# A change to a kernel

A Trainium2 kernel in raw Bass. Each change is traced through the code before it is run; then its result is given, and at the end why.

## The inputs

From the reference program:

~~~python
kernel_name = 'mk_macaron_d1_jaxref_r8_fc5962'
_drawn_inputs = setup_inputs
def setup_inputs(seed: int=0):
    np.random.seed(seed)
    _w = jnp.asarray
    def _L0_attn_setup():
        import jax, jax.numpy as jnp
        import numpy as np
        B, S, D, H = (2, 256, 128, 16)
        HD = D // H
        MAX_BIAS = 8.0
        def _alibi_bias(T, Sk, dtype):
            slopes = (2.0 ** (-MAX_BIAS / H)) ** jnp.arange(1, H + 1, dtype=dtype)
            qpos = jnp.arange(T)[:, None]
            kpos = jnp.arange(Sk)[None, :]
            rel = -jnp.abs(kpos - qpos).astype(dtype)
            return slopes[:, None, None] * rel[None]
        key = jax.random.key(seed)
        ks = jax.random.split(key, 5)
        sc = 1.0 / np.sqrt(D)
        return {'x': jax.random.normal(ks[0], (B, S, D), jnp.float32), 'Wq': jax.random.normal(ks[1], (D, D), jnp.float32) * sc, 'bq': jnp.zeros((D,), jnp.float32), 'Wk': jax.random.normal(ks[2], (D, D), jnp.float32) * sc, 'bk': jnp.zeros((D,), jnp.float32), 'Wv': jax.random.normal(ks[3], (D, D), jnp.float32) * sc, 'bv': jnp.zeros((D,), jnp.float32), 'Wo': jax.random.normal(ks[4], (D, D), jnp.float32) * sc, 'bo': jnp.zeros((D,), jnp.float32)}
    _L0_attn_in = _L0_attn_setup()
    def _L0_ffn_setup():
        import jax, jax.numpy as jnp
        import numpy as np
        B, T, D, E, TOP_K = (4, 512, 128, 8, 2)
        CAPACITY_FACTOR = 1.5
        key = jax.random.key(seed)
        k1, k2, k3 = jax.random.split(key, 3)
        x = jax.random.normal(k1, (B, T, D), dtype=jnp.float32)
        Wr = jax.random.normal(k2, (E, D), dtype=jnp.float32) * 0.02
        We = jax.random.normal(k3, (E, D, D), dtype=jnp.float32) * 0.02
        return {'x': x, 'Wr': Wr, 'We': We}
    _L0_ffn_in = _L0_ffn_setup()
    _d = {'L0_attn_x': _L0_attn_in['x'], 'L0_attn_Wq': _L0_attn_in['Wq'], 'L0_attn_bq': _L0_attn_in['bq'], 'L0_attn_Wk': _L0_attn_in['Wk'], 'L0_attn_bk': _L0_attn_in['bk'], 'L0_attn_Wv': _L0_attn_in['Wv'], 'L0_attn_bv': _L0_attn_in['bv'], 'L0_attn_Wo': _L0_attn_in['Wo'], 'L0_attn_bo': _L0_attn_in['bo'], 'L0_ffn_Wr': _L0_ffn_in['Wr'], 'L0_ffn_We': _L0_ffn_in['We']}
    _x0 = _d['L0_attn_x']
    _d['L0_attn_x'] = jax.random.normal(jax.random.fold_in(jax.random.key(seed), 1), (16, 512, 128), dtype=_x0.dtype)
    del _x0
    return _d
def setup_inputs(seed=0):
    import zlib
    import numpy as np
    out = dict(_drawn_inputs(seed))
    spreads = {'L0_attn_bq': (0.0, 0.333),
     'L0_attn_bk': (0.0, 0.8),
     'L0_attn_bv': (0.0, 0.1),
     'L0_attn_bo': (0.0, 0.1)}
    factors = {}
    for name, (base, spread) in spreads.items():
        noise = np.random.default_rng([zlib.crc32(name.encode()), seed]).standard_normal(out[name].shape)
        drawn = base * np.exp(spread * noise) if base else spread * noise
        out[name] = jnp.asarray(drawn.astype(out[name].dtype))
    for name, factor in factors.items():
        out[name] = (out[name] * factor).astype(out[name].dtype)
    return out
~~~

## The kernel

This version passes the check below. Parts that the changes do not touch are left out, as marked.

~~~python
from contextlib import ExitStack
import numpy as np
import concourse.bass as bass
from concourse import mybir
F32 = mybir.dt.float32
U32 = mybir.dt.uint32
BF16 = mybir.dt.bfloat16
ALU = mybir.AluOpType
ACT = mybir.ActivationFunctionType
AX = mybir.AxisListType
P = 128
NSEQ, S, D = 16, 512, 128
T = S // P
H, HD = 16, 8
E, TOP_K = 8, 2
# ... lines 16 to 31 left out
GROUPS = H // 4
VW = 32
VS = 16
# ... lines 35 to 42 left out
def after(b, n):
    return not isinstance(b, int) or b > n
class Consts:
    def __init__(self, nc, ctx):
# ... lines 47 to 50 left out
        before = (i[:, None] < i[None, :]).astype(np.float64)
# ... lines 52 to 64 left out
        self.ident = f[:, 0:P]
# ... lines 66 to 71 left out
        at = np.arange(S) % P
# ... lines 73 to 93 left out
def moe_layer(nc, tag, x, consts, Wr, We, x_in=None, out=None, ahead=None):
    with ExitStack() as ctx:
        def sb(name, shape, dt=F32):
            return ctx.enter_context(nc.sbuf_tensor(f"{tag}_{name}", shape, dt))
        def ps(name, shape):
            return ctx.enter_context(nc.psum_tensor(f"{tag}_{name}", shape, F32))
        def sem(name):
            return ctx.enter_context(nc.semaphore(f"{tag}_{name}"))
# ... lines 102 to 108 left out
        hn = sb("hn", [P, T, D])
        hT = [sb(f"hT{i}", [P, S]) for i in range(2)]
        L = sb("L", [P, T, E])
# ... lines 112 to 124 left out
        HE = E // 2
# ... lines 126 to 178 left out
        def _(sp):
            if x_in is not None:
                src = x_in.rearrange("b (t p) d -> p (b t) d", p=P)
                def load(b, u):
                    sp.dma_start(sequence(b), src[:, bass.ds(b * T, T), :]).then_inc(x_loaded[u], DMA)
                load(0, 0)
                for dst, c in consts.loads:
                    sp.dma_start(dst[:], c).then_inc(consts.placed, DMA)
                load(1, 1)
            sp.dma_start(we[:], We.rearrange("e d f -> d e f")).then_inc(w_in, DMA)
            with nc.allow_non_contiguous_dma(reason="the router's 1024 weights, once"):
                sp.dma_start(wrT[:], Wr.rearrange("e d -> d e")).then_inc(w_in, DMA)
            if x_in is not None:
                with sp.Fori(1, NSEQ // 2) as i:
                    for u in range(2):
                        sp.wait_ge(x_loaded[u], i * DMA)
# ... lines 195 to 197 left out
            if out is not None:
                dst = out.rearrange("b (t p) d -> p (b t) d", p=P)
                with sp.Fori(0, NSEQ - 1) as b:
                    sp.wait_ge(part_step, b * (3 * T) + (3 * T + 1))
                    sp.dma_start(dst[:, bass.ds(b * T, T), :], sequence(b)).then_inc(stored, DMA)
                sp.wait_ge(part_step, NSEQ * 3 * T)
                sp.dma_start(dst[:, (NSEQ - 1) * T:NSEQ * T, :], sequence(NSEQ - 1)).then_inc(stored, DMA)
                sp.wait_ge(stored, NSEQ * DMA)
        @block.tensor
        def _(pe):
            def turn_h(b, par):
# ... lines 209 to 211 left out
                for t in range(T):
                    mm = nc.tensor.transpose(hT_ps[:, t * P:(t + 1) * P], hn[:, t, :], consts.ident)
                mm.then_inc(hT_out, 1)
            def logits(b, par):
# ... lines 216 to 218 left out
                for t in range(T):
                    mm = nc.tensor.matmul(route_ps[:, 0, t, :], hT[par][:, t * P:(t + 1) * P], wrT[:],
                                          start=True, stop=True)
                mm.then_inc(logits_out, 1)
            def places(b):
                pe.wait_ge(route_step, b * RT + PICKED)
                nc.tensor.matmul(route_ps[:, 1, :, :], consts.before_b, picks[:], start=True, stop=False)
                for s in range(1, T):
                    mm = nc.tensor.matmul(route_ps[:, 1, s:T, :], consts.ones_b, picks[:, 0:T - s, :],
                                          start=False, stop=(s == T - 1))
                mm.then_inc(places_out, 1)
# ... lines 230 to 234 left out
            def experts_hi(b, par, t):
                if after(b, 0) or t >= 2:
                    pe.wait_ge(scaled_done, b * T + t - 1)
                nc.tensor.matmul(hi_ps[t % 2][:], hT[par][:, t * P:(t + 1) * P], we[:, HE:E, :],
                                 start=True, stop=True).then_inc(hi_out, 1)
            def step(b, par, half, this, next1, next2):
                if next1:
                    turn_h(b + 1, 1 - par)
                if this:
                    experts_lo(b, par, 0)
                    experts_hi(b, par, 0)
                if next1:
                    logits(b + 1, 1 - par)
                if this:
                    for t in (1, 2):
# ... lines 250 to 259 stand in the diff
        @block.scalar
        def _(act):
            def normalise(b, par):
                act.wait_ge(nmr_done, b + 1)
                if after(b, 0):
                    act.wait_ge(hT_out, b)
                for t in range(T):
                    ins = nc.scalar.activation(hn[:, t, :], xt(b, t), ACT.Identity,
                                               bias=nmr[:, t:t + 1], scale=rstd[:, t:t + 1])
                ins.then_inc(hn_done, 1)
            def copy_hT(b, par):
# ... lines 271 to 273 left out
                nc.scalar.activation(hT[par][:], hT_ps[:], ACT.Copy).then_inc(hT_copied, 1)
            def exp_gap(b):
                act.wait_ge(route_step, b * RT + GAP)
                nc.scalar.activation(egap[:], gap[:], ACT.Exp).then_inc(egap_done, 1)
            def scale_products(b, par, t):
# ... lines 279 to 283 left out
                for e in range(HE):
                    ins = nc.scalar.activation(scaled[t % 2][:, e, :], hi_ps[t % 2][:, e, :], ACT.Copy,
                                               scale=gates[par][:, t, HE + e:HE + e + 1])
# ... lines 287 to 305 left out
        def _(pool):
            def take_root(b):
# ... lines 308 to 310 left out
                nc.gpsimd.tensor_tensor(rstd[:], veps[:], consts.half_neg, ALU.pow).then_inc(rstd_done, 1)
            def sum_parts(b, t):
                n = b * T + t
                pool.wait_ge(scaled_done, n + 1)
                nc.gpsimd.tensor_tensor(part2[t % 2][:], scaled[t % 2][:, 0:2, :], scaled[t % 2][:, 2:4, :],
                                        ALU.add).then_inc(part_step, 1)
# ... lines 317 to 321 left out
                nc.gpsimd.tensor_tensor(part1[t % 2][:], part2[t % 2][:, 0, :], part2[t % 2][:, 1, :],
                                        ALU.add).then_inc(part_step, 1)
            def add_parts(b, t):
                pool.wait_ge(part_step, (b * T + t) * 3 + 2)
                pool.wait_ge(acc_step, added(b, t, HE - 1))
                nc.gpsimd.tensor_tensor(xt(b, t), xt(b, t), part1[t % 2][:], ALU.add).then_inc(part_step, 1)
# ... lines 328 to 333 left out
            pool.wait_ge(consts.placed, consts.N_PLACED)
# ... lines 335 to 340 left out
        def _(dve):
# ... lines 342 to 360 left out
            def shift_mean(b):
                dve.wait_ge(rstd_done, b + 1)
                nc.vector.scalar_tensor_tensor(out=nmr[:], in0=mean_var[:, :, 0], scalar=-1.0, in1=rstd[:],
                                               op0=ALU.mult, op1=ALU.mult).then_inc(nmr_done, 1)
# ... lines 365 to 367 left out
            def route(b, par, n):
                done = b * RT
                if n == 0:
                    dve.wait_ge(logits_out, b + 1)
                    nc.vector.tensor_copy(L[:], route_ps[:, 0]).then_inc(route_step, 1)
# ... lines 373 to 392 left out
                elif n == 4:
                    dve.wait_ge(route_step, done + 6)
                    nc.vector.tensor_tensor(picks[:], first[:], second[:], ALU.add).then_inc(route_step, 1)
                elif n == 5:
                    dve.wait_ge(egap_done, b + 1)
                    nc.vector.tensor_scalar(den[:], egap[:], 1.0, 2.0, ALU.add, ALU.mult).then_inc(route_step, 1)
                    nc.vector.tensor_tensor(g2[:], second[:], over_e(egap[:].unsqueeze(2)), ALU.mult).then_inc(
                        route_step, 1)
                elif n == 6:
                    dve.wait_ge(route_step, done + 9)
                    nc.vector.reciprocal(w1[:], den[:])
                    nc.vector.tensor_tensor(g12[:], g2[:], first[:], ALU.add).then_inc(route_step, 1)
                elif n == 7:
                    dve.wait_ge(route_step, done + 10)
                    nc.vector.tensor_tensor(gw[:], g12[:], over_e(w1[:].unsqueeze(2)), ALU.mult).then_inc(
                        route_step, 1)
                elif n == 8:
# ... lines 410 to 413 left out
                    nc.vector.scalar_tensor_tensor(out=gates[par][:], in0=route_ps[:, 1], scalar=float(CAP),
                                                   in1=gw[:], op0=ALU.is_lt, op1=ALU.mult).then_inc(
                        route_step, 1)
            def add_expert(b, par, t, e):
                if e > 0:
                    dve.wait_ge(acc_step, added(b, t, e - 1))
                nc.vector.scalar_tensor_tensor(out=xt(b, t), in0=lo_ps[t][:, e, :],
                                               scalar=gates[par][:, t, e:e + 1], in1=xt(b, t),
                                               op0=ALU.mult, op1=ALU.add).then_inc(acc_step, 1)
# ... lines 423 to 449 left out
            dve.wait_ge(consts.placed, consts.N_PLACED)
            statistics(0, 0, 0)
            aggregate(0)
            add_eps(0)
            shift_mean(0)
            all_steps(dve, step)
# ... lines 456 to 466 stand in the diff
             (2, 8): "normalise0", (2, 9): "normalise1", (2, 10): "normalise2", (3, 0): "normalise3"}
FINISH = {(3, 3): "add_output"}
PV_AFTER = {3: 0, 5: 1, 7: 2, 9: 3}
MAX_UNITS = 11
EXP_UNITS = 10
MASK_UNITS = 4
# ... lines 473 to 481 left out
class AttentionOperands:
    def __init__(self, nc, ctx, consts, Wq, bq, Wk, bk, Wv, bv, Wo, bo):
        def sb(name, shape, dt=F32):
            return ctx.enter_context(nc.sbuf_tensor(f"att_{name}", shape, dt))
        self.nc, self.consts = nc, consts
        self.w = {n: sb(n, [P, D]) for n in ("wq", "wk", "wv", "wo")}
        self.weights = list(zip(self.w.values(), (Wq, Wk, Wv, Wo)))
        self.bq_col, self.bk_col = sb("bq_col", [P, 1]), sb("bk_col", [P, 1])
        self.bv_col, self.bo_rows = sb("bv_col", [P, 1]), sb("bo_rows", [P, D])
# ... lines 491 to 498 left out
    def load(self, eng):
        for dst, src in self.weights:
            eng.dma_start(dst[:], src).then_inc(self.weights_in, DMA)
        bq, bk, bv, bo = self.biases
        eng.dma_start(self.bq_col[:], bq.rearrange("(p a) -> p a", a=1)).then_inc(self.weights_in, DMA)
        eng.dma_start(self.bk_col[:], bk.rearrange("(p a) -> p a", a=1)).then_inc(self.weights_in, DMA)
        eng.dma_start(self.bv_col[:], bv.rearrange("(p a) -> p a", a=1)).then_inc(self.weights_in, DMA)
        eng.dma_start(self.bo_rows[:], bo.partition_broadcast(P)).then_inc(self.weights_in, DMA)
        for i in range(2):
            for ab in range(2):
                r = ab * SIDE
                eng.dma_start(self.q_st[i][r + ALIBI_ROW:r + SIDE], self.consts.q_rows).then_inc(self.rows_in, DMA)
                eng.dma_start(self.k_st[i][r + ALIBI_ROW:r + SIDE], self.consts.k_rows[ab]).then_inc(self.rows_in, DMA)
# ... lines 512 to 519 left out
def attention(nc, x, consts, ops):
    scratch = nc.dram_tensor("qk_parts", [2, 2, len(Q_PARTS), 2, HD, PAIRS, S], BF16, kind="Internal").ap()
    w, q_st, k_st, v = ops.w, ops.q_st, ops.k_st, ops.v
    bq_col, bk_col, bv_col, bo_rows = ops.bq_col, ops.bk_col, ops.bv_col, ops.bo_rows
    with ExitStack() as ctx:
        def sb(name, shape, dt=F32):
            return ctx.enter_context(nc.sbuf_tensor(f"att_{name}", shape, dt))
        def ps(name, shape):
            return ctx.enter_context(nc.psum_tensor(f"att_{name}", shape, F32))
        def sem(name):
            return ctx.enter_context(nc.semaphore(f"att_{name}"))
# ... lines 531 to 536 left out
        hn = sb("hn", [P, T, D])
        hT = both(lambda i: sb(f"hT{i}", [P, S]))
        qk = both(lambda i: sb(f"qk{i}", [P, S]))
        rest = both(lambda i: sb(f"rest{i}", [P, S]))
        parts = both(lambda i: sb(f"parts{i}", [P, 3, S], BF16))
        neg_max = both(lambda i: sb(f"neg_max{i}", [P, 2, 2, PAIRS // 2, T], BF16))
        shift = sb("shift", [T * H // 2, P], BF16)
        probs = both(lambda i: sb(f"probs{i}", [P, EXP_UNITS, S]))
        oT = sb("oT", [P, S])
        rden = sb("rden", [P, T, PAIRS])
        bv_cols = sb("bv_cols", [P, P])
        out_bias = sb("out_bias", [P, D])
# ... lines 549 to 559 stand in the diff
        bn_done, stats_done, eps_added = sem("bn_done"), sem("stats_done"), sem("eps_added")
        rstd_done = sem("rstd_done")
        nmr_done = sem("nmr_done")
# ... lines 563 to 566 left out
        scratch_in = both(lambda i: both(lambda s: sem(f"scratch_in{i}{s}")))
        stack_in = both(lambda i: both(lambda hf: sem(f"stack_in{i}{hf}")))
        shift_in = both(lambda i: both(lambda hf: sem(f"shift_in{i}{hf}")))
# ... lines 570 to 603 stand in the diff
        def sequence(b):
            return x[:, bass.ds(b * (T * D), T * D)].rearrange("p (t d) -> p t d", d=D)
        def all_steps(eng, step):
            for b in range(-3, 2):
                step(b, b % 2, b // 2)
            with eng.Fori(1, NSEQ // 2 - 2) as i:
# ... lines 610 to 615 left out
        def walk(b, par, half, on_max=None, on_exp=None, on_pv=None, on_side=None, on_prepare=None):
            for g in range(GROUPS):
                for n in range(MAX_UNITS):
# ... lines 619 to 628 left out
                    if on_side and n in SIDE_WORK[g] and present(b, SIDE_WORK[g][n]):
                        on_side(b, par, half, SIDE_WORK[g][n])
                    if on_pv and n in PV_AFTER:
                        if g > 0 and there(b):
                            on_pv(b, par, g - 1, PV_AFTER[n])
                        if g == 0 and there(b - 1):
                            on_pv(b - 1, 1 - par, GROUPS - 1, PV_AFTER[n])
        def dve_splits(b, which):
            return isinstance(b, int) and b == 0 and which == "k"
# ... lines 638 to 644 stand in the diff
                ins = ops_of.tensor_scalar(parts[s][:, 0], qk[s][:], 1.0, 1.0, ALU.mult, ALU.mult)
            elif n == 1:
                eng.wait_ge(split_step[s], b * 4 + 1)
                ins = ops_of.tensor_tensor(rest[s][:], qk[s][:], parts[s][:, 0], ALU.subtract)
            elif n == 2:
                eng.wait_ge(split_step[s], b * 4 + 2)
                eng.sem_inc(passed, 1)
                ins = ops_of.tensor_scalar(parts[s][:, 1], rest[s][:], 1.0, 1.0, ALU.mult, ALU.mult)
            else:
                eng.wait_ge(split_step[s], b * 4 + 3)
# ... lines 655 to 657 left out
        def _(sp):
            def store_parts(b, par, half, side):
                for part, terms in enumerate(PART_TERMS[side]):
                    sp.wait_ge(split_step[side], b * 4 + (1, 3, 4)[part])
                    dst = scratch[par, side, terms].rearrange("t u d r s -> (u d r) t s")
                    sp.dma_start(dst, parts[side][:, part].unsqueeze(1).to_broadcast(list(dst.shape))).then_inc(
                        scratch_in[par][side], DMA)
# ... lines 665 to 671 stand in the diff
                    if hf == 0:
                        sp.wait_ge(scratch_in[par][side], half * (SCRATCH_DMAS * DMA) + SCRATCH_DMAS * DMA)
                    for ab in range(2):
# ... lines 675 to 681 stand in the diff
            def step(b, par, half):
                if there(b):
                    place_shift(b, par, half, 1)
# ... lines 685 to 691 left out
                    stack(b + 2, par, half + 1, 1)
            all_steps(sp, step)
        @block.tensor
# ... lines 695 to 736 stand in the diff
                    pe.wait_ge(masked, b * NK + (g + 1) * MASK_UNITS)
# ... lines 738 to 744 stand in the diff
                                          probs[g % 2][:, n, c:c + S - j * P], start=(ab == 0 and j == 0),
                                          stop=(ab == 1 and j == T - 1))
# ... lines 747 to 851 stand in the diff
                t = int(what[-1])
# ... lines 853 to 859 stand in the diff
                walk(b, par, half, None, exponentiate, copy_values, side, normalise)
            act.wait_ge(ops.weights_in, ops.N_WEIGHTS)
            nc.scalar.activation(bq_scaled[:], bq_col[:], ACT.Copy, scale=HD ** -0.5).then_inc(bias_scaled, 1)
            act.wait_ge(bias_scaled, 1)
            all_steps(act, step)
        @block.gpsimd
        def _(pool):
# ... lines 867 to 873 stand in the diff
                    views = [group[:, 8:10, 0:3:2, :].rearrange("p n a c -> p (n a) c")]
                else:
                    views = [group[:, n - 3:n + 1, a, :] for a in ((0,) if n == 3 else (0, 3))]
# ... lines 877 to 879 left out
            def prepare(b, par, half, what):
# ... lines 881 to 883 left out
                elif what == "take_root":
# ... lines 885 to 887 left out
                    nc.gpsimd.tensor_tensor(rstd[:], veps[:], consts.half_neg, ALU.pow).then_inc(rstd_done, 1)
                elif what == "add_bias":
                    pool.wait_ge(hn_done, b * T + T)
                    seq = sequence(b)
                    if not after(b, 0):
                        pool.wait_ge(bias_ready, 1)
# ... lines 894 to 900 stand in the diff
            def step(b, par, half):
                walk(b, par, half, on_exp=mask, on_prepare=prepare)
            pool.wait_ge(ops.weights_in, ops.N_WEIGHTS)
            all_steps(pool, step)
        @block.vector
# ... lines 906 to 917 stand in the diff
                elif what == "statistics":
                    if after(b, 0):
                        dve.wait_ge(nmr_done, b)
# ... lines 921 to 923 left out
                elif what == "aggregate":
# ... lines 925 to 929 left out
                elif what == "add_eps":
                    dve.wait_ge(stats_done, b + 1)
                    if after(b, 0):
                        dve.wait_ge(rstd_done, b)
                    nc.vector.tensor_scalar(veps[:], mean_var[:, :, 1], EPS, 0.0, ALU.add, ALU.add).then_inc(eps_added, 1)
                elif what == "shift_mean":
                    dve.wait_ge(rstd_done, b + 1)
# ... lines 937 to 959 stand in the diff
        x = ctx.enter_context(nc.sbuf_tensor("x", [P, NSEQ * T * D], F32))
        consts = Consts(nc, ctx)
        ops = AttentionOperands(nc, ctx, consts, Wq, bq, Wk, bk, Wv, bv, Wo, bo)
        moe_layer(nc, "moe1", x, consts, Wr, We, x_in=x_in, ahead=ops)
        attention(nc, x, consts, ops)
        moe_layer(nc, "moe2", x, consts, Wr, We, out=out)
_INS = ["L0_attn_x", "L0_attn_Wq", "L0_attn_bq", "L0_attn_Wk", "L0_attn_bk", "L0_attn_Wv", "L0_attn_bv",
        "L0_attn_Wo", "L0_attn_bo", "L0_ffn_Wr", "L0_ffn_We"]
def kernel(**inputs):
# ... lines 969 to 976 left out
    args = [nc.dram_tensor(n, list(a.shape), mybir.dt.from_np(a.dtype), kind="ExternalInput").ap()
            for n, a in arrays.items()]
    args.append(nc.dram_tensor("out", [NSEQ, S, D], F32, kind="ExternalOutput").ap())
# ... lines 980 to 982 left out
~~~

## The check

Each version is built for the chip and then run in the instruction-level simulator with its race detector on. The run must end, and the outputs must be finite and agree with the reference within bounds. A version can fail by a data race, a semaphore race, a deadlock, NaN or inf, wrong values, a read of memory that it has not written, or a refusal by the build. The simulator fills memory that was never written with NaN and refuses most reads of bytes that still belong to an earlier tile. The race detector takes semaphore waits and drains, with what follows from them, as order. Queue order serves between TensorE's matmuls and transposes, except in the row-tile case below; on another engine it does not order a compute instruction's write after an earlier compute instruction's read, whatever the distance. It also counts as data races, when nothing orders them, two engines on one PSUM bank and 32-partition quadrant, reads included; two matmuls from different row tiles of one tiling mode into one bank and quadrant; and two Pool instructions in which different Q7 cores both read or both write the same 16 partitions, the cores being counted from each operand's start partition. A wait on an engine's compute instruction covers its earlier compute instructions. Most reads of SBUF or PSUM bytes last written under another tensor's name are refused, padding included.

## Change 1, to the kernel above

~~~diff
--- before.py
+++ after.py
@@ -250,10 +250,9 @@
                         experts_lo(b, par, t)
                         experts_hi(b, par, t)
                     experts_lo(b, par, 3)
+                    experts_hi(b, par, 3)
                 if next1:
                     places(b + 1)
-                if this:
-                    experts_hi(b, par, 3)
             pe.wait_ge(consts.placed, consts.N_PLACED)
             pe.wait_ge(w_in, 2 * DMA)
             all_steps(pe, step)
@@ -456,11 +455,12 @@
             for e in (2, 3):
                 add_expert(NSEQ - 1, 1, T - 1, e)
 SIDE_WORK = [
-    {2: "project_q", 4: "shift_hi", 8: "project_k"},
-    {1: "turn_o1", 6: "project_v"},
-    {1: "turn_o", 6: "shift_lo", 10: "output"},
-    {1: "turn_o0", 8: "turn_h"},
+    {2: "project_q", 4: "shift_hi", 7: "project_k"},
+    {1: "turn_o1", 5: "project_v"},
+    {1: "turn_o", 5: "shift_lo", 9: "output"},
+    {1: "turn_o0", 7: "turn_h"},
 ]
+DVE_SIDE = ("turn_o0", "turn_o1")
 PREPARE = {(0, 5): "split_q0", (0, 6): "split_q1", (0, 7): "split_q2", (0, 8): "split_q3",
            (0, 10): "split_k0", (1, 0): "split_k1", (1, 1): "split_k2", (1, 2): "split_k3", (2, 5): "add_bias"}
 NORMALISE = {(2, 0): "statistics", (2, 1): "aggregate", (2, 2): "add_eps", (2, 3): "take_root", (2, 7): "shift_mean",
@@ -549,11 +549,10 @@
         o = sb("o", [P, T, D])
         o_fm = sb("o_fm", [P, S])
         y = sb("y", [P, T, D])
-        RING = 3
-        max_ps = [ps(f"max{i}", [P, S]) for i in range(RING)]
-        exp_ps = [ps(f"exp{i}", [P, S]) for i in range(RING)]
+        DVE_RING, ACT_RING = 4, 3
+        dve_ps = [ps(f"for_dve{i}", [P, S]) for i in range(DVE_RING)]
+        act_ps = [ps(f"for_act{i}", [P, S]) for i in range(ACT_RING)]
         pv_ps = ps("pv", [P, S])
-        side_ps = ps("side", [P, S])
         bias_scaled = sem("bias_scaled")
         bv_spread, bias_out, bias_ready = sem("bv_spread"), sem("bias_out"), sem("bias_ready")
         pool_passed, dve_passed = sem("pool_passed"), sem("dve_passed")
@@ -570,34 +569,53 @@
         SCRATCH_DMAS = 3
         STACK_DMAS = 5
         SHIFT_DMAS = 1
-        max_out = sem("max_out")
-        max_read = sem("max_read")
-        exp_out = sem("exp_out")
-        exp_done = sem("exp_done")
+        dve_out, dve_read = sem("dve_out"), sem("dve_read")
+        act_out, act_read = sem("act_out"), sem("act_read")
         masked = sem("masked")
         pv_out = sem("pv_out")
         pv_read = sem("pv_read")
-        turned = sem("turned")
-        side_read = sem("side_read")
         rden_done = sem("rden_done")
-        NM, NE, NK = GROUPS * MAX_UNITS, GROUPS * EXP_UNITS, GROUPS * MASK_UNITS
+        NK = GROUPS * MASK_UNITS
         HALVES = GROUPS // 2
-        order = [what for g in SIDE_WORK for what in g.values()]
+        dve_order, act_order = [], []
+        for g in range(GROUPS):
+            for n in range(MAX_UNITS):
+                dve_order.append((g, n))
+                if n < EXP_UNITS:
+                    act_order.append((g, n))
+                if n in SIDE_WORK[g]:
+                    (dve_order if SIDE_WORK[g][n] in DVE_SIDE else act_order).append(SIDE_WORK[g][n])
         def present(b, what):
             if not isinstance(b, int):
                 return True
             offset = {"turn_h": 3, "project_q": 2, "project_k": 2, "project_v": 1, "shift_lo": 1, "shift_hi": 0,
                       "turn_o1": -1, "turn_o": -1, "output": -1, "turn_o0": 0}[what]
             return 0 <= b + offset < NSEQ
-        L = len(order)
-        before = {-3: 0}
-        for n in range(-2, NSEQ + 2):
-            before[n] = before[n - 1] + sum(present(n - 1, what) for what in order)
-        def use(b, what):
-            here = order[:order.index(what) + 1]
+        def in_dve_ring(b, what):
+            return 0 <= b + 1 < NSEQ if isinstance(what, tuple) else present(b, what)
+        def in_act_ring(b, what):
+            return 0 <= b < NSEQ if isinstance(what, tuple) else present(b, what)
+        def counts(order, here):
+            before = {-3: 0}
+            for b in range(-2, NSEQ + 2):
+                before[b] = before[b - 1] + sum(here(b - 1, what) for what in order)
+            return before
+        dve_before, act_before = counts(dve_order, in_dve_ring), counts(act_order, in_act_ring)
+        assert 2 * len(dve_order) % DVE_RING == 0 and 2 * len(act_order) % ACT_RING == 0
+        def dve_unit(b, what):
+            ahead = dve_order[:dve_order.index(what)]
             if isinstance(b, int):
-                return before[b] + sum(present(b, w) for w in here)
-            return b * L + (before[2] - 2 * L + len(here))
+                return dve_before[b] + sum(in_dve_ring(b, w) for w in ahead)
+            return b * len(dve_order) + (dve_before[2] - 2 * len(dve_order) + len(ahead))
+        def act_unit(b, what):
+            ahead = act_order[:act_order.index(what)]
+            if isinstance(b, int):
+                return act_before[b] + sum(in_act_ring(b, w) for w in ahead)
+            return b * len(act_order) + (act_before[2] - 2 * len(act_order) + len(ahead))
+        def dve_bank(b, par, what):
+            return dve_ps[dve_unit(b if isinstance(b, int) else 2 + par, what) % DVE_RING]
+        def act_bank(b, par, what):
+            return act_ps[act_unit(b if isinstance(b, int) else 2 + par, what) % ACT_RING]
         block = ctx.enter_context(nc.Block())
         def xt(b, t):
             return x[:, bass.ds((b * T + t) * D, D)]
@@ -638,7 +656,7 @@
         def split(eng, ops_of, passed, b, par, half, what):
             s, n = int(what[-2] == "k"), int(what[-1])
             if n == 0:
-                eng.wait_ge(side_read, use(b - 2, "project_k" if s else "project_q"))
+                eng.wait_ge(act_read, act_unit(b - 2, "project_k" if s else "project_q") + 1)
                 if after(b, 0):
                     eng.wait_ge(scratch_in[1 - par][s], (half + par) * (SCRATCH_DMAS * DMA))
                 eng.sem_inc(passed, 1)
@@ -665,7 +683,7 @@
             def stack(b, par, half, hf):
                 pairs = slice(hf * PAIRS // 2, (hf + 1) * PAIRS // 2)
                 if after(b, 1):
-                    sp.wait_ge(exp_out, (b - 2) * NE + (hf + 1) * NE // 2)
+                    sp.wait_ge(act_out, act_unit(b - 2, (2 * hf + 1, EXP_UNITS - 1)) + 1)
                 sp.dma_start(q_st[par][SHIFT_ROW:SHIFT_ROW + SIDE + 1:SIDE, pairs, :],
                              consts.no_shift).then_inc(stack_in[par][hf], DMA)
                 for side, dst in enumerate((q_st[par], k_st[par])):
@@ -675,7 +693,7 @@
                         sp.dma_start(dst[ab * SIDE:ab * SIDE + HEAD_ROWS, pairs, :],
                                      scratch[par, side, :, ab, :, pairs]).then_inc(stack_in[par][hf], DMA)
             def place_shift(b, par, half, hf):
-                sp.wait_ge(side_read, use(b if hf else b - 1, "shift_hi" if hf else "shift_lo"))
+                sp.wait_ge(act_read, act_unit(b if hf else b - 1, "shift_hi" if hf else "shift_lo") + 1)
                 pairs = slice(hf * PAIRS // 2, (hf + 1) * PAIRS // 2)
                 sp.dma_start(q_st[par][SHIFT_ROW:SHIFT_ROW + SIDE + 1:SIDE, pairs, :],
                              shift[:]).then_inc(shift_in[par][hf], DMA)
@@ -695,42 +713,36 @@
         def _(pe):
             def take_max_scores(b, par, half, g, n):
                 i, heads = max_unit(n)
-                m = g * MAX_UNITS + n
+                unit, bank = dve_unit(b - 1, (g, n)), dve_bank(b - 1, 1 - par, (g, n))
                 if n == 0 and g in (0, 2):
                     pe.wait_ge(stack_in[par][g // 2], half * (STACK_DMAS * DMA) + STACK_DMAS * DMA)
-                if m >= RING:
-                    pe.wait_ge(max_read, b * NM + (m - RING + 1))
-                elif after(b, 0):
-                    last = max(k for k in range(NM) if k % RING == m % RING)
-                    pe.wait_ge(max_read, (b - 1) * NM + (last + 1))
+                if not isinstance(unit, int) or unit >= DVE_RING:
+                    pe.wait_ge(dve_read, unit - DVE_RING + 1)
                 width = (i + 1) * P
                 half_at, ab = g // 2, 1 - g % 2
                 for c, hh in enumerate(heads):
                     r, at, low = 4 * half_at + hh, c * width, ab * SIDE
                     if i > 0:
-                        nc.tensor.matmul(max_ps[m % RING][:, at:at + width - P],
+                        nc.tensor.matmul(bank[:, at:at + width - P],
                                          q_st[par][low:low + FAR_ROW, r, i * P:(i + 1) * P],
                                          k_st[par][low:low + FAR_ROW, r, 0:width - P], start=True, stop=True)
-                    mm = nc.tensor.matmul(max_ps[m % RING][:, at + width - P:at + width],
+                    mm = nc.tensor.matmul(bank[:, at + width - P:at + width],
                                           q_st[par][low:low + SIDE, r, i * P:(i + 1) * P],
                                           k_st[par][low:low + SIDE, r, width - P:width], start=True, stop=True)
-                mm.then_inc(max_out, 1)
+                mm.then_inc(dve_out, 1)
             def take_exp_scores(b, par, half, g, n):
-                m = g * EXP_UNITS + n
+                unit, bank = act_unit(b, (g, n)), act_bank(b, par, (g, n))
                 if n == 0 and g in (0, 2):
                     pe.wait_ge(shift_in[par][g // 2], half * (SHIFT_DMAS * DMA) + SHIFT_DMAS * DMA)
-                if m >= RING:
-                    pe.wait_ge(exp_done, b * NE + (m - RING + 1))
-                elif after(b, 0):
-                    last = max(k for k in range(NE) if k % RING == m % RING)
-                    pe.wait_ge(exp_done, (b - 1) * NE + (last + 1))
+                if not isinstance(unit, int) or unit >= ACT_RING:
+                    pe.wait_ge(act_read, unit - ACT_RING + 1)
                 low = (g % 2) * SIDE
                 for hh, j, c in exp_unit(n):
                     r = 4 * (g // 2) + hh
-                    mm = nc.tensor.matmul(exp_ps[m % RING][:, c:c + S - j * P],
+                    mm = nc.tensor.matmul(bank[:, c:c + S - j * P],
                                           k_st[par][low:low + FINE_ROW, r, j * P:(j + 1) * P],
                                           q_st[par][low:low + FINE_ROW, r, j * P:S], start=True, stop=True)
-                mm.then_inc(exp_out, 1)
+                mm.then_inc(act_out, 1)
             def weigh_values(b, par, g, j):
                 half_at, ab = divmod(g, 2)
                 if j == 0:
@@ -738,7 +750,7 @@
                     if ab == 0 and (g > 0 or after(b, 0)):
                         pe.wait_ge(pv_read, b * HALVES + half_at)
                     if g == 0:
-                        pe.wait_ge(side_read, use(b - 1, "project_v"))
+                        pe.wait_ge(act_read, act_unit(b - 1, "project_v") + 1)
                 for hh in range(4):
                     n, c = next((n, c) for n in range(EXP_UNITS) for h, jj, c in exp_unit(n) if (h, jj) == (hh, j))
                     mm = nc.tensor.matmul(pv_ps[VW * hh:VW * (hh + 1), j * P:S], v[par][:, j, 4 * half_at + hh, ab, :],
@@ -747,105 +759,114 @@
                 if j == T - 1:
                     mm.then_inc(pv_out, 1)
             def side(b, par, half, what):
-                n = use(b, what)
-                if not isinstance(n, int) or n > 1:
-                    pe.wait_ge(side_read, n - 1)
+                if what in DVE_SIDE:
+                    unit, bank = dve_unit(b, what), dve_bank(b, par, what)
+                    if not isinstance(unit, int) or unit >= DVE_RING:
+                        pe.wait_ge(dve_read, unit - DVE_RING + 1)
+                else:
+                    unit, bank = act_unit(b, what), act_bank(b, par, what)
+                    if not isinstance(unit, int) or unit >= ACT_RING:
+                        pe.wait_ge(act_read, unit - ACT_RING + 1)
                 if what == "turn_h":
                     pe.wait_ge(hn_done, (b + 3) * T + T)
                     for t in range(T):
-                        mm = nc.tensor.transpose(side_ps[:, t * P:(t + 1) * P], hn[:, t, :], consts.ident)
+                        mm = nc.tensor.transpose(bank[:, t * P:(t + 1) * P], hn[:, t, :], consts.ident)
                 elif what in ("project_q", "project_k"):
-                    mm = nc.tensor.matmul(side_ps[:], w["wq" if what == "project_q" else "wk"][:], hT[par][:],
+                    if what == "project_q":
+                        pe.wait_ge(act_read, act_unit(b - 1, "turn_h") + 1)
+                    mm = nc.tensor.matmul(bank[:], w["wq" if what == "project_q" else "wk"][:], hT[par][:],
                                           start=True, stop=True)
                 elif what == "project_v":
                     for t in range(T):
-                        mm = nc.tensor.matmul(side_ps[:, t * P:(t + 1) * P], hT[1 - par][:, t * P:(t + 1) * P],
+                        mm = nc.tensor.matmul(bank[:, t * P:(t + 1) * P], hT[1 - par][:, t * P:(t + 1) * P],
                                               w["wv"][:], start=True, stop=True)
                 elif what in ("shift_lo", "shift_hi"):
                     hi = what == "shift_hi"
-                    pe.wait_ge(max_read, (b if hi else b + 1) * NM + (NM if hi else NM // 2))
-                    mm = nc.tensor.transpose(side_ps[0:T * H // 2, 0:P // 2].bitcast(BF16),
+                    pe.wait_ge(dve_read, dve_unit(b - 1 if hi else b, (3 if hi else 1, MAX_UNITS - 1)) + 1)
+                    mm = nc.tensor.transpose(bank[0:T * H // 2, 0:P // 2].bitcast(BF16),
                                              neg_max[par if hi else 1 - par][:, int(hi)], consts.ident_b)
                 elif what == "turn_o":
-                    pe.wait_ge(side_read, use(b, "turn_o1"))
+                    pe.wait_ge(dve_read, dve_unit(b, "turn_o1") + 1)
                     for t in range(T):
-                        mm = nc.tensor.transpose(side_ps[:, t * P:(t + 1) * P], o[:, t, :], consts.ident)
+                        mm = nc.tensor.transpose(bank[:, t * P:(t + 1) * P], o[:, t, :], consts.ident)
                 elif what == "output":
+                    pe.wait_ge(act_read, act_unit(b, "turn_o") + 1)
                     for t in range(T):
-                        mm = nc.tensor.matmul(side_ps[:, t * P:(t + 1) * P], o_fm[:, t * P:(t + 1) * P],
+                        mm = nc.tensor.matmul(bank[:, t * P:(t + 1) * P], o_fm[:, t * P:(t + 1) * P],
                                               w["wo"][:], start=True, stop=True)
                 else:
                     hf = int(what[-1])
                     pe.wait_ge(pv_read, (b - 1 if hf else b) * HALVES + (hf + 1))
                     for t in range(T):
-                        mm = nc.tensor.transpose(side_ps[:, t * P:(t + 1) * P], oT[:, t * P:(t + 1) * P], consts.ident)
-                mm.then_inc(turned, 1)
+                        mm = nc.tensor.transpose(bank[:, t * P:(t + 1) * P], oT[:, t * P:(t + 1) * P], consts.ident)
+                mm.then_inc(dve_out if what in DVE_SIDE else act_out, 1)
             def step(b, par, half):
                 walk(b, par, half, take_max_scores, take_exp_scores, weigh_values, side)
             pe.wait_ge(ops.weights_in, ops.N_WEIGHTS)
             pe.wait_ge(ops.rows_in, ops.N_ROWS)
             pe.wait_ge(ops.v_set, ops.N_V)
             pe.wait_ge(bv_spread, 1)
-            nc.tensor.matmul(side_ps[:, 0:D], bv_cols[:], w["wo"][:], start=True, stop=True).then_inc(bias_out, 1)
+            nc.tensor.matmul(dve_ps[0][:, 0:D], bv_cols[:], w["wo"][:], start=True, stop=True).then_inc(bias_out, 1)
             pe.wait_ge(bias_ready, 1)
             all_steps(pe, step)
         @block.scalar
         def _(act):
             def exponentiate(b, par, half, g, n):
-                m = g * EXP_UNITS + n
-                act.wait_ge(exp_out, b * NE + (m + 1))
+                act.wait_ge(act_out, act_unit(b, (g, n)) + 1)
                 if n == 0:
                     if g >= 2:
                         act.wait_ge(pv_out, b * GROUPS + (g - 1))
                     elif after(b, 0):
                         act.wait_ge(pv_out, (b - 1) * GROUPS + (g + 3))
-                nc.scalar.activation(probs[g % 2][:, n, :], exp_ps[m % RING][:], ACT.Exp).then_inc(exp_done, 1)
+                nc.scalar.activation(probs[g % 2][:, n, :], act_bank(b, par, (g, n))[:], ACT.Exp).then_inc(
+                    act_read, 1)
             def copy_values(b, par, g, j):
                 if j < T - 1 or g % 2 == 0:
                     return
                 hf = g // 2
                 act.wait_ge(pv_out, b * GROUPS + (g + 1))
                 if hf == 1:
-                    act.wait_ge(turned, use(b, "turn_o0"))
+                    act.wait_ge(dve_out, dve_unit(b, "turn_o0") + 1)
                 elif after(b, 0):
-                    act.wait_ge(turned, use(b, "turn_o1"))
+                    act.wait_ge(dve_out, dve_unit(b, "turn_o1") + 1)
                 nc.scalar.activation(oT[:], pv_ps[:], ACT.Copy).then_inc(pv_read, 1)
             def side(b, par, half, what):
-                if what in ("turn_o0", "turn_o1"):
+                if what in DVE_SIDE:
                     return
-                act.wait_ge(turned, use(b, what))
+                act.wait_ge(act_out, act_unit(b, what) + 1)
+                bank = act_bank(b, par, what)
                 if what == "project_v":
                     if after(b, 0):
                         act.wait_ge(pv_out, b * GROUPS)
                     nc.scalar.activation(
                         v[1 - par][:].rearrange("p t r s c -> p t r (s c)").rearrange(
                             "p t r (k c) -> p t r k c", c=VS)[:, :, :, 0:4:3, 0:HD],
-                        side_ps[:].rearrange("p (t r s c) -> p t r s c", t=T, s=2, c=HD),
-                        ACT.Copy).then_inc(side_read, 1)
+                        bank[:].rearrange("p (t r s c) -> p t r s c", t=T, s=2, c=HD),
+                        ACT.Copy).then_inc(act_read, 1)
                 elif what == "output":
                     if after(b, 1):
                         act.wait_ge(y_added, b - 1)
-                    nc.scalar.activation(y[:], side_ps[:].rearrange("p (t d) -> p t d", d=D),
-                                         ACT.Copy).then_inc(side_read, 1)
+                    nc.scalar.activation(y[:], bank[:].rearrange("p (t d) -> p t d", d=D),
+                                         ACT.Copy).then_inc(act_read, 1)
                 elif what == "turn_h":
-                    nc.scalar.activation(hT[1 - par][:], side_ps[:], ACT.Copy).then_inc(side_read, 1)
+                    nc.scalar.activation(hT[1 - par][:], bank[:], ACT.Copy).then_inc(act_read, 1)
                 elif what in ("project_q", "project_k"):
                     s = int(what == "project_k")
                     if after(b, -2):
                         act.wait_ge(split_step[s], (b + 1) * 4 + 4)
-                    nc.scalar.activation(qk[s][:], side_ps[:], ACT.Identity,
+                    nc.scalar.activation(qk[s][:], bank[:], ACT.Identity,
                                          bias=(bk_col if s else bq_scaled)[:],
-                                         scale=1.0 if s else HD ** -0.5).then_inc(side_read, 1)
+                                         scale=1.0 if s else HD ** -0.5).then_inc(act_read, 1)
                 elif what in ("shift_lo", "shift_hi"):
                     hi = what == "shift_hi"
                     if hi:
                         act.wait_ge(shift_in[par][0], (half + 1) * (SHIFT_DMAS * DMA))
                     elif after(b, -1):
                         act.wait_ge(shift_in[par][1], (half + 1) * (SHIFT_DMAS * DMA))
-                    nc.scalar.activation(shift[:], side_ps[0:T * H // 2, 0:P // 2].bitcast(BF16),
-                                         ACT.Copy).then_inc(side_read, 1)
+                    nc.scalar.activation(shift[:], bank[0:T * H // 2, 0:P // 2].bitcast(BF16),
+                                         ACT.Copy).then_inc(act_read, 1)
                 elif what == "turn_o":
-                    nc.scalar.activation(o_fm[:], side_ps[:], ACT.Copy).then_inc(side_read, 1)
+                    nc.scalar.activation(o_fm[:], bank[:], ACT.Copy).then_inc(act_read, 1)
             def normalise(b, par, half, what):
                 if what[:-1] != "normalise":
                     return
@@ -853,7 +874,7 @@
                 if t == 0:
                     act.wait_ge(nmr_done, b + 1)
                     if after(b, 0):
-                        act.wait_ge(turned, use(b - 4, "turn_h"))
+                        act.wait_ge(act_out, act_unit(b - 4, "turn_h") + 1)
                 nc.scalar.activation(hn[:, t, :], xt(b, t), ACT.Identity,
                                      bias=nmr[:, t:t + 1], scale=rstd[:, t:t + 1]).then_inc(hn_done, 1)
             def step(b, par, half):
@@ -867,7 +888,7 @@
             def mask(b, par, half, g, n):
                 if n not in (3, 7, EXP_UNITS - 1):
                     return
-                pool.wait_ge(exp_done, b * NE + (g * EXP_UNITS + n + 1))
+                pool.wait_ge(act_read, act_unit(b, (g, n)) + 1)
                 pool.sem_inc(pool_passed, 1)
                 group = probs[g % 2][:].rearrange("p n (a c) -> p n a c", c=P)
                 if n == EXP_UNITS - 1:
@@ -894,7 +915,7 @@
                     nc.gpsimd.tensor_tensor(seq, seq, out_bias[:].unsqueeze(1).to_broadcast([P, T, D]),
                                             ALU.add).then_inc(bias_added, 1)
                 elif what == "add_output":
-                    pool.wait_ge(side_read, use(b + 1, "output"))
+                    pool.wait_ge(act_read, act_unit(b + 1, "output") + 1)
                     pool.wait_ge(bias_added, b + 1)
                     seq = sequence(b)
                     nc.gpsimd.tensor_tensor(seq, seq, y[:], ALU.add).then_inc(y_added, 1)
@@ -906,12 +927,11 @@
         def _(dve):
             def find_max(b, par, half, g, n):
                 i, heads = max_unit(n)
-                m = g * MAX_UNITS + n
-                dve.wait_ge(max_out, b * NM + (m + 1))
+                dve.wait_ge(dve_out, dve_unit(b - 1, (g, n)) + 1)
                 width = (i + 1) * P
                 nc.vector.tensor_reduce(neg_max[par][:, g // 2, 1 - g % 2, heads[0]:heads[0] + len(heads), i],
-                                        max_ps[m % RING][:, 0:len(heads) * width].rearrange("p (r k) -> p r k", k=width),
-                                        AX.X, ALU.max, negate=True).then_inc(max_read, 1)
+                                        dve_bank(b - 1, 1 - par, (g, n))[:, 0:len(heads) * width].rearrange("p (r k) -> p r k", k=width),
+                                        AX.X, ALU.max, negate=True).then_inc(dve_read, 1)
             def statistics(b, par, half, what):
                 if what[:-2] == "split_" and dve_splits(b, what[-2]):
                     split(dve, nc.vector, dve_passed, b, par, half, what)
@@ -937,23 +957,27 @@
                     nc.vector.scalar_tensor_tensor(out=nmr[:], in0=mean_var[:, :, 0], scalar=-1.0, in1=rstd[:],
                                                    op0=ALU.mult, op1=ALU.mult).then_inc(nmr_done, 1)
             def side(b, par, half, what):
-                if what in ("turn_o0", "turn_o1"):
+                if what in DVE_SIDE:
                     hf = int(what[-1])
                     c = b - 1 if hf else b
-                    dve.wait_ge(turned, use(b, what))
-                    heads = side_ps[:].rearrange("p (t h c) -> p t h c", t=T, c=VS)
+                    dve.wait_ge(dve_out, dve_unit(b, what) + 1)
+                    if hf:
+                        dve.wait_ge(dve_read, dve_unit(b - 1, "turn_o0") + 1)
+                    elif after(b, 0):
+                        dve.wait_ge(dve_read, dve_unit(b, "turn_o1") + 1)
+                    heads = dve_bank(b, par, what)[:].rearrange("p (t h c) -> p t h c", t=T, c=VS)
                     nc.vector.reciprocal(rden[:].unsqueeze(3), heads[:, :, :, HD:HD + 1]).then_inc(rden_done, 1)
                     dve.wait_ge(rden_done, c * HALVES + (hf + 1))
                     nc.vector.tensor_tensor(o[:, :, hf * PAIRS * HD:(hf + 1) * PAIRS * HD].rearrange("p t (h c) -> p t h c", c=HD),
                                             heads[:, :, :, 0:HD], rden[:].unsqueeze(3).to_broadcast([P, T, PAIRS, HD]),
-                                            ALU.mult).then_inc(side_read, 1)
+                                            ALU.mult).then_inc(dve_read, 1)
             def step(b, par, half):
                 walk(b, par, half, find_max, None, None, side, statistics)
             dve.wait_ge(ops.weights_in, ops.N_WEIGHTS)
             dve.wait_ge(ops.v_set, ops.N_V)
             nc.vector.tensor_copy(bv_cols[:], bv_col[:].to_broadcast([P, P])).then_inc(bv_spread, 1)
             dve.wait_ge(bias_out, 1)
-            nc.vector.tensor_tensor(out_bias[:], side_ps[:, 0:D], bo_rows[:], ALU.add).then_inc(bias_ready, 1)
+            nc.vector.tensor_tensor(out_bias[:], dve_ps[0][:, 0:D], bo_rows[:], ALU.add).then_inc(bias_ready, 1)
             all_steps(dve, step)
 def macaron(nc, x_in, Wq, bq, Wk, bk, Wv, bv, Wo, bo, Wr, We, out):
     with ExitStack() as ctx:
~~~

### Trace

1. Hunks in order.
- The MoE hunk moves `experts_hi(b, par, 3)` ahead of `places(b + 1)` (hi_ps[1], scaled_done).
- SIDE_WORK moves project_k, project_v, shift_lo, output and turn_h one slot earlier, and adds DVE_SIDE.
- PSUM: max_ps 3 + exp_ps 3 + side + pv becomes dve_ps 4 + act_ps 3 + pv.
- Semaphores: max_out, max_read, exp_out, exp_done, turned and side_read become dve_out, dve_read, act_out and act_read. New unit and bank functions count them.
- split, stack, place_shift, mask and add_output get re-indexed waits.
- PE, ACT and DVE bodies get the new banks and waits. project_q, output and rden gain waits. The bias matmul uses dve_ps[0].

2. MoE move. `pe.wait_ge(scaled_done, b * T + t - 1)` at t=3 needs scaled tiles t=0,1 of b. places(b+1) now queues behind that. scale_products(b,1) needs hi(b,1), already issued, gates(b) from the previous step's route, and freed scaled[1]. Does anything on that path need places(b+1)? Only route n=8 of b+1 is printed as its consumer, writing gates[1-par]. exp_gap(b+1) needs GAP, before PICKED. ACT's and DVE's step orders are left out. No printed line closes a cycle, and hi(b,2) already waited for scaled(b,0) ahead of places.

3. Space and asserts. 4+3+1 tensors of [128,512] fp32 are 8 banks, all of PSUM, as 3+3+1+1 were. dve_order is 44+2 = 46, and 92 % 4 = 0. act_order is 40+8 = 48, and 96 % 3 = 0. Both asserts hold.

4. Counts against increments. DVE ring: find_max increments dve_read once, and a side's final tensor_tensor once; the reciprocal uses rden_done. ACT ring: exponentiate and all eight other sides each increment act_read once. PE increments dve_out or act_out once per unit by the same test. The order at one n, max or exp before side, agrees with the lists if the walk's left-out lines call them so; its printed lines put side before pv.

5. Symbolic base. dve_before[2]: steps -1, 0, 1 give 44+45+46 = 135, so the formula is b*46+43+ahead. At b=2: 135. act_before[2] is 1+3+5+46+48 = 103, giving b*48+7+ahead; b=2 gives 103. Do references to b-1 at b=2 go wrong? Step 1 has every item present (turn_o1, turn_o and output have offset -1, so 0), so the formula is exact there. Does any reach step 0? stack(b+2) subtracts 2, giving the step itself; split uses seq b = step+2, minus 2, the step itself. So does normalise's b-4: hn of seq b is made in step b-3, so it refers to the step before. No symbolic reference lands on step 0, where it would be one low.

6. Banks in the loop. The unit at b=2i+u exceeds that at 2+u by a multiple of 92 (or 96), so the bank is the same mod 4 (mod 3). find_max and take_max_scores receive b = step+1 and par flipped; `dve_bank(b - 1, 1 - par, ...)` restores both. The last steps are counted as integers: output and turn_o1 at b=16 are within the table, which runs to 17. The lowest key, -3, comes from project_q at b=-2 asking turn_h of step -3.

7. Bank reuse. Unit u waits `dve_read, unit - DVE_RING + 1`, so the reader of u-4 is finished; the same with 3 for ACT. Units 0 to 3 have no wait; is dve_ps[0] free then? The bias matmul writes it, DVE reads it and increments bias_ready, and PE waits `bias_ready, 1` before all_steps. Matmuls of different row groups (low 0 or SIDE) and full-height transposes follow one another in a bank only through that read, so no row-tile pair is unordered. dve_ps is touched by PE and DVE only, act_ps by PE and ACT only.

8. Unwritten reads. exp reads all 512 columns: 10 units over 4 heads cover 512+384+256+128 = 1280 columns each, 5120 = 10*512, so full units. find_max reads len(heads)*width, what PE wrote. shift reads the [32, 64] region the transpose wrote. The other sides write whole banks under the same tensor name.

9. The old single side bank serialised every side through side_read; which orders went away? hT: project_q now waits act_read of turn_h(b-1); project_k and project_v come later on PE. ACT's overwrite of hT[1-par] at (3,7) waits act_out of turn_h, which PE completes after project_v (1,5), since matmuls complete in program order. That is the Trainium skill's statement on its TensorE page.

10. o and o_fm. turn_o waits dve_read of turn_o1(b), covering turn_o0 of step b-1. turn_o0(b) overwrites o only after its own dve_out, issued behind turn_o on PE. output waits act_read of turn_o; next step's o_fm write waits act_out of a unit behind the previous output.

11. rden. reciprocal overwrites what the previous tensor_tensor read. Queue order would not cover this on DVE. For turn_o1, `dve_read, dve_unit(b - 1, "turn_o0") + 1`; for turn_o0, `dve_unit(b, "turn_o1") + 1` when b > 0. First trip: turn_o0 at b=0 has no predecessor. The two alternate, so each write has its wait; the RAW is on rden_done, c*2+hf+1.

12. oT and pv. copy_values hf=1 of seq b waits dve_out of turn_o0(b); hf=0 waits turn_o1(b) for b>0, the transpose of seq b-1's hf1. Both are exactly the last readers of oT.

13. neg_max and shift. shift_hi waits the last max (3,10) of step b-1, and shift_lo (2,5) that of (1,10) in the same step. find_max overwrites neg_max[par] behind dve_out, so after the transposes of seq b-2. shift's buffer still waits on shift_in. v: pv_out b*4 before the write, act_read of project_v(b-1) before group 0's matmuls.

14. q_st: stack waits act_out of exp (1,9) or (3,9). Masks wait act_read of exp units 3, 7, 9, then probs reuse waits pv_out. y waits y_added; add_output waits output of step b+1 for seq b.

15. Cycles? project_k at (0,7) precedes split_k0 at (0,10). turn_h (3,7) needs normalise3 at (3,0), fed by shift_mean (2,7) and take_root (2,3). output (2,9) needs turn_o (2,1), and y_added from step b-1's (3,3). turn_o0 (3,1) needs the copy at (2,9). DVE blocked at (2,7) waits Pool, which waits at most for exp (2,3), already issued by PE. Every edge points back in the walk.

16. Weighing. No fault emerges. The riskiest new access is the reciprocal's overwrite of rden, closed by the added dve_read waits; next is hT's read in project_q, closed by its act_read wait. What remains is the left-out walk order and the MoE step order on ACT. The forecast is a pass.

Verdict before the run: it passes the check (chance of passing: 84 in 100).

### Result

The version passed the check.

## Why change 1 passed

A near version failed with a data race:

~~~text
RaceCondition: Single-core race (core 0)
WRITE(att_hT0) without proper synchronization with prior op READ(att_hT0) which is PE instruction #327, but this WRITE is only synchronized with PE instructions through #325.
Prior Instruction I-2198 :  PE Matmult out=[dt.float32@att_for_act2_set:[[512, 128], [1, 512]]] in=[dt.float32@att_hT0_set:[[512, 128], [1, 512]], dt.float32@att_wk_set:[[128, 128], [1, 128]]] start_tensor_calc=True stop_tensor_calc=True tile_size=(128, 128) tile_position=(0, 0)  update:S[att_act_out]++1
[cut]
~~~

From that version to this one:

~~~diff
--- before.py
+++ after.py
@@ -576,5 +576,5 @@
         pv_read = sem("pv_read")
         rden_done = sem("rden_done")
-        NM, NE, NK = GROUPS * MAX_UNITS, GROUPS * EXP_UNITS, GROUPS * MASK_UNITS
+        NK = GROUPS * MASK_UNITS
         HALVES = GROUPS // 2
         dve_order, act_order = [], []
@@ -773,4 +773,6 @@
                         mm = nc.tensor.transpose(bank[:, t * P:(t + 1) * P], hn[:, t, :], consts.ident)
                 elif what in ("project_q", "project_k"):
+                    if what == "project_q":
+                        pe.wait_ge(act_read, act_unit(b - 1, "turn_h") + 1)
                     mm = nc.tensor.matmul(bank[:], w["wq" if what == "project_q" else "wk"][:], hT[par][:],
                                           start=True, stop=True)
@@ -789,4 +791,5 @@
                         mm = nc.tensor.transpose(bank[:, t * P:(t + 1) * P], o[:, t, :], consts.ident)
                 elif what == "output":
+                    pe.wait_ge(act_read, act_unit(b, "turn_o") + 1)
                     for t in range(T):
                         mm = nc.tensor.matmul(bank[:, t * P:(t + 1) * P], o_fm[:, t * P:(t + 1) * P],
@@ -959,4 +962,8 @@
                     c = b - 1 if hf else b
                     dve.wait_ge(dve_out, dve_unit(b, what) + 1)
+                    if hf:
+                        dve.wait_ge(dve_read, dve_unit(b - 1, "turn_o0") + 1)
+                    elif after(b, 0):
+                        dve.wait_ge(dve_read, dve_unit(b, "turn_o1") + 1)
                     heads = dve_bank(b, par, what)[:].rearrange("p (t h c) -> p t h c", t=T, c=VS)
                     nc.vector.reciprocal(rden[:].unsqueeze(3), heads[:, :, :, HD:HD + 1]).then_inc(rden_done, 1)
~~~

The easiest place to break is `hT` in the prologue. In the passing kernel one side bank and `pe.wait_ge(side_read, n - 1)` made `project_q` wait for ACT's copy of the preceding `turn_h`. With a ring of three, a unit waits only for the reader of the unit three before it.

Step -3 takes one ACT-ring unit, `turn_h`, unit 0; its copy writes `hT[1 - par]`, which is `hT0`. In step -2, `project_q` and `project_k` are units 1 and 2 and read `hT0`. Since `unit >= ACT_RING` is false, neither has a ring wait. Only the added `pe.wait_ge(act_read, act_unit(b - 1, "turn_h") + 1)` orders them after the copy; `project_k` follows `project_q` on PE.

The near version lacks that line. Its message names a read of `att_hT0` with `att_wk` into `att_for_act2`, which fits unit 2, and a write synchronised only through #325, likely the last `turn_h` transpose. So PE read `hT0` before ACT's copy wrote it. The rule is the check's: a compute instruction's write needs a wait or drain, with what follows from them, after an earlier compute instruction's read of the same bytes.

Step -1 has the same gap, one unit apart. In step 0 three exp units stand between, in later steps five, and the ring wait covers the copy.

On a chip. No chip run of this version is shown, and a pass in the simulator leaves that open.

The trace in hindsight. Step 9 decided it: "project_q now waits act_read of turn_h(b-1)" is the line whose absence failed in the near version. It did not say that the line matters only in steps -2 and -1, where no exp units fill the ring; step 16 put this risk second, behind `rden`.

Step 5 has one slip, which decides nothing: on the ACT ring a symbolic reference to step 0 would be two low for units ahead of `turn_o`, not one, since step 0 lacks both `turn_o` and `output`. The recounts hold: 46 and 48 units, 135 and 103, offsets 43 and 7.

Steps 2, 4, 6 and 8 leaned on left-out lines: the MoE step order, the walk's order, the arguments it passes, and the contents of `exp_unit`. The pass settles these for the simulator run.

To carry over. When a single buffer whose wait ordered every use becomes a ring, list the data orders that wait also gave, and test each in the first steps, where units are absent and the ring wait does not yet apply.
